# Final step unrolled with the output stage folded into it, the row stream moved to later positions, and the step-boundary work on the vector engine reordered

A Trainium2 kernel in raw Bass, reviewed for correctness before it was run.

## The reference

~~~python
import numpy as np
import jax
import jax.numpy as jnp
def _softmax(x, axis=-1):
    return jax.nn.softmax(x, axis=axis)
def _gelu(x):
    return jax.nn.gelu(x, approximate=True)
def _silu(x):
    return jax.nn.silu(x)
def _sigmoid(x):
    return jax.nn.sigmoid(x)
def _layernorm(x, axis=-1, eps=1e-05):
    m = jnp.mean(x, axis=axis, keepdims=True)
    v = jnp.var(x, axis=axis, keepdims=True)
    return (x - m) / jnp.sqrt(v + eps)
def _scatter_add(tgt, idx, src, axis=0):
    return tgt.at[idx].add(src)
def _segment_sum(src, seg, n):
    return jax.ops.segment_sum(src, seg, n)
kernel_name = 'mk_adj_preln_d1_adj_r2_d2340b'
def setup_inputs(seed: int=0):
    np.random.seed(seed)
    _w = jnp.asarray
    def _rec_inputs():
        import jax
        import jax.numpy as jnp
        _gk = jax.random.key(seed)
        x = -0.0005207 + 1.001 * jax.random.normal(jax.random.fold_in(_gk, 1), (8192, 128), jnp.float32)
        _a = jax.random.bernoulli(jax.random.fold_in(_gk, 2), 0.000244141, (8192, 8192))
        _a = jnp.logical_or(_a, jnp.swapaxes(_a, -1, -2))
        _a = jnp.logical_or(_a, jnp.eye(8192, dtype=bool))
        _af = _a.astype(jnp.float32)
        _af = _af * jax.random.uniform(jax.random.fold_in(_gk, 3), (8192, 8192), jnp.float32, 0.05, 1)
        adj = _af
        return (x, adj)
    x, adj = _rec_inputs()
    def _L0_gnn_setup():
        import jax, jax.numpy as jnp
        import numpy as np
        N = 4096
        D_IN = 128
        D_OUT = 128
        key = jax.random.key(seed)
        k1, k2, k3 = jax.random.split(key, 3)
        x = jax.random.normal(k1, (N, D_IN), dtype=jnp.float32)
        adj = jax.random.uniform(k2, (N, N), dtype=jnp.float32)
        W = jax.random.normal(k3, (D_OUT, D_IN), dtype=jnp.float32) * (1.0 / np.sqrt(D_IN))
        return {'x': x, 'adj': adj, 'W': W}
    _L0_gnn_all = _L0_gnn_setup()
    _L0_gnn_in = {k: v for k, v in _L0_gnn_all.items() if k in ('W',)}
    del _L0_gnn_all
    return {'x': x, 'adj': adj, 'L0_gnn_W': _L0_gnn_in['W']}
def reference(x, adj, L0_gnn_W):
    import jax
    import jax.numpy as jnp
    def _L0_gnn_ref(x, adj, W):
        import jax, jax.numpy as jnp
        import numpy as np
        N = 4096
        D_IN = 128
        D_OUT = 128
        A_hat = adj + jnp.eye(adj.shape[0], dtype=adj.dtype)
        d_inv_sqrt = jnp.sum(A_hat, axis=1) ** (-0.5)
        A_norm = d_inv_sqrt[:, None] * A_hat * d_inv_sqrt[None, :]
        support = x @ W.T
        out = A_norm @ support
        return jax.nn.relu(out)
    h = jnp.maximum(_layernorm(x, axis=-1), 0.0)
    x = x + _L0_gnn_ref(h, adj, L0_gnn_W)
    return x
_drawn_inputs = setup_inputs
def setup_inputs(seed=0):
    import zlib
    import numpy as np
    out = dict(_drawn_inputs(seed))
    spreads = {}
    factors = {}
    for name, (base, spread) in spreads.items():
        noise = np.random.default_rng([zlib.crc32(name.encode()), seed]).standard_normal(out[name].shape)
        drawn = base * np.exp(spread * noise) if base else spread * noise
        out[name] = jnp.asarray(drawn.astype(out[name].dtype))
    for name, factor in factors.items():
        out[name] = (out[name] * factor).astype(out[name].dtype)
    return out
~~~

## The kernel before

This version passed the check below.

~~~python
import concourse.bass as bass
from concourse import mybir
from contextlib import ExitStack
F32 = mybir.dt.float32
F32R = mybir.dt.float32r
ALU = mybir.AluOpType
ACT = mybir.ActivationFunctionType
AX = mybir.AxisListType
def gnn_kernel(nc: bass.Bass, x: bass.AP, adj: bass.AP, w: bass.AP, out: bass.AP):
    P = 128
    N, D = x.shape
    G = 512
    NB = N // G
    R = G // P
    NT = N // P
    VU = 4
    GROUPS = NB // VU
    XC = 4
    TX = NT // XC
    EPS = 1e-5
    CHAIN_X = TX + 5
    CHAIN_D = 1 + R
    adj_v = adj.rearrange("(i r p) j -> i p r j", r=R, p=P)
    x_v = x.rearrange("(t p) f -> p t f", p=P)
    out_v = out.rearrange("(t p) f -> p t f", p=P)
    ctx = ExitStack()
    with ctx:
        def sb(name, shape, dt=F32):
            return ctx.enter_context(nc.sbuf_tensor(name, shape, dt))
        def pb(name, shape):
            return ctx.enter_context(nc.psum_tensor(name, shape, F32))
        def sem(name):
            return ctx.enter_context(nc.semaphore(name))
        ident = sb("ident", [P, P])
        w_sb = sb("w_sb", [D, D])
        wT = sb("wT", [D, D])
        support = sb("support", [P, NT, D])
        acc = sb("acc", [D, N])
        col = [sb(f"col{i}", [P, R, G]) for i in range(VU)]
        row = [sb(f"row{i}", [P, R, G]) for i in range(VU)]
        hi = [sb(f"hi{i}", [P, 2 * G], F32R) for i in range(4)]
        lo = [sb(f"lo{i}", [P, 2 * G], F32R) for i in range(4)]
        s_hi = [sb(f"s_hi{i}", [P, R, D], F32R) for i in range(2)]
        s_lo = [sb(f"s_lo{i}", [P, R, D], F32R) for i in range(2)]
        part = sb("part", [P, NT, NB])
        total = sb("total", [P, R])
        power = sb("power", [P, TX])
        root = sb("root", [P, R])
        dinv = sb("dinv", [P, NT])
        stats = sb("stats", [P, NT, 6])
        mean2 = sb("mean2", [P, NT])
        gap = sb("gap", [P, NT])
        var = sb("var", [P, NT])
        rstd = sb("rstd", [P, NT])
        shift = sb("shift", [P, NT])
        h = [sb(f"h{i}", [P, R, D]) for i in range(2)]
        hT = [sb(f"hT{i}", [D, R * P]) for i in range(2)]
        unread = [h[0].rearrange("p r d -> p (r d)"), h[1].rearrange("p r d -> p (r d)"), hT[0], hT[1]]
        fin = [sb(f"fin{i}", [D, G]) for i in range(2)]
        y = [sb(f"y{i}", [P, R, D]) for i in range(2)]
        xin = [sb(f"xin{i}", [P, R, D]) for i in range(2)]
        o = [sb(f"o{i}", [P, R, D]) for i in range(2)]
        tp = [pb(f"tp{i}", [P, 2 * G]) for i in range(2)]
        prod = [pb(f"prod{i}", [P, G]) for i in range(2)]
        pre = [pb(f"pre{i}", [P, G]) for i in range(2)]
        ld_w, ident_ok, wT_ps, wT_ok = sem("ld_w"), sem("ident_ok"), sem("wT_ps"), sem("wT_ok")
        ld_x = [sem(f"ld_x{i}") for i in range(XC)]
        ld_col = [sem(f"ld_col{i}") for i in range(VU)]
        ld_row = [sem(f"ld_row{i}") for i in range(VU)]
        stats_chain, stats_ok = sem("stats_chain"), sem("stats_ok")
        var_ok, rstd_ok, total_ok, root_ok = sem("var_ok"), sem("rstd_ok"), sem("total_ok"), sem("root_ok")
        h_ok, hT_ps, hT_ok, sup_ps, sup_ok = sem("h_ok"), sem("hT_ps"), sem("hT_ok"), sem("sup_ps"), sem("sup_ok")
        row_done = sem("row_done")
        tp_done, hi_done, lo_done = sem("tp_done"), sem("hi_done"), sem("lo_done")
        used = sem("used")
        bank_free = sem("bank_free")
        degree_chain, s_ready = sem("degree_chain"), sem("s_ready")
        fin_ok, back_done, t_ok, y_ok, o_ok = sem("fin_ok"), sem("back_done"), sem("t_ok"), sem("y_ok"), sem("o_ok")
        ld_xin = [sem(f"ld_xin{i}") for i in range(2)]
        st_out = [sem(f"st_out{i}") for i in range(2)]
        passed = {e: sem(f"passed_{e}") for e in ("sp", "act", "dve", "pool")}
        block = ctx.enter_context(nc.Block())
        def stand(eng, name):
            eng.sem_inc(passed[name], 1)
        def later(k, g, c, ahead):
            g, c = g + (c + ahead) // VU, (c + ahead) % VU
            return (k + 1, g - GROUPS, c) if isinstance(g, int) and g >= GROUPS else (k, g, c)
        def target(k, g, c):
            return (k + 1 + g * VU + c) & (NB - 1)
        def within(value, least, most):
            return value if isinstance(value, int) else value.with_bounds(min_val=least, max_val=most)
        def either(eng, a, b, then, otherwise):
            if isinstance(b, int) and (b <= 0 or isinstance(a, int)):
                if b > 0 and a < b:
                    then()
                elif otherwise is not None:
                    otherwise()
                return
            with eng.If(a < b):
                then()
            if otherwise is not None:
                with eng.Else():
                    otherwise()
        def groups(eng, body):
            with eng.Fori(0, NB // 2 - 1) as k2:
                for par in range(2):
                    k = k2 * 2 + par
                    with eng.Fori(0, GROUPS - 1) as g:
                        body(k, par, g, False, False)
                    body(k, par, GROUPS - 1, True, False)
            for par in range(2):
                k = NB - 2 + par
                with eng.Fori(0, GROUPS - 1) as g:
                    body(k, par, g, False, False)
                body(k, par, GROUPS - 1, True, par == 1)
        @block.sync
        def _(sp):
            def load_row(i, j, c):
                sp.dma_start(row[c][:], adj_v[bass.ds(i, 1), :, :, bass.ds(j * G, G)]
                             .rearrange("a p r c -> (a p) r c")).then_inc(ld_row[c], 16)
            def load_col(k, g, c):
                i = target(k, g, c)
                sp.dma_start(col[c][:], adj_v[bass.ds(i, 1), :, :, bass.ds(k * G, G)]
                             .rearrange("a p r c -> (a p) r c")).then_inc(ld_col[c], 16)
            sp.dma_start(w_sb[:], w).then_inc(ld_w, 16)
            assert XC == VU
            for q in range(XC):
                sp.dma_start(support[:, q * TX:(q + 1) * TX, :], x_v[:, q * TX:(q + 1) * TX, :]).then_inc(ld_x[q], 16)
                load_row(0, q, q)
            with sp.Fori(1, GROUPS) as g:
                for c in range(VU):
                    sp.wait_ge(row_done, (g - 1) * VU + c + 1)
                    stand(sp, "sp")
                    load_row(0, g * VU + c, c)
            for c in range(VU):
                load_col(0, 0, c)
                sp.wait_ge(row_done, NB - VU + c + 1)
                load_row(1, 1 + c, c)
            def body(k, par, g, step_end, end):
                for c in range(VU):
                    v = k * NB + g * VU + c
                    if not end:
                        sp.wait_ge(lo_done, 2 * v + 2)
                        stand(sp, "sp")
                        load_col(*later(k, g, c, VU))
                        kr, gr, _ = later(k, g, c, VU)
                        j = gr * VU + c
                        sp.wait_ge(row_done, v + NB + 1)
                        stand(sp, "sp")
                        either(sp, j, NB - 1 - kr,
                               lambda: load_row(within(kr + 1, 1, NB - 1), within(kr + 1 + j, 1, NB - 1), c),
                               lambda: sp.sem_inc(ld_row[c], 16))
            groups(sp, body)
            def load_xin(i, c):
                sp.dma_start(xin[c][:], x_v[:, bass.ds(i * R, R), :]).then_inc(ld_xin[c], 16)
            load_xin(0, 0)
            load_xin(1, 1)
            with sp.Fori(0, NB // 2 - 1) as m:
                for c in range(2):
                    i = 2 * m + c
                    sp.wait_ge(o_ok, i + 1)
                    stand(sp, "sp")
                    sp.dma_start(out_v[:, bass.ds(i * R, R), :], o[c][:]).then_inc(st_out[c], 16)
                    load_xin(i + 2, c)
            for c in range(2):
                i = NB - 2 + c
                sp.wait_ge(o_ok, i + 1)
                sp.dma_start(out_v[:, i * R:(i + 1) * R, :], o[c][:]).then_inc(st_out[c], 16)
            for c in range(2):
                sp.wait_ge(st_out[c], 16 * NB // 2)
        @block.gpsimd
        def _(pool):
            nc.gpsimd.memset(ident[:], 0.0).then_inc(ident_ok, 1)
            pool.wait_ge(ident_ok, 1)
            nc.gpsimd.affine_select(out=ident[:], in_=ident[:], compare_op=ALU.not_equal, fill=1.0, base=0,
                                    pattern=[[-1, P]], channel_multiplier=1).then_inc(ident_ok, 1)
            nc.gpsimd.memset(power[:], -0.5).then_inc(ident_ok, 1)
            pool.wait_ge(ident_ok, 3)
            for q in range(XC):
                pool.wait_ge(var_ok, q + 1)
                ts = slice(q * TX, (q + 1) * TX)
                nc.gpsimd.tensor_tensor(rstd[:, ts], var[:, ts], power[:], ALU.pow).then_inc(rstd_ok, 1)
            with pool.Fori(0, NB) as k:
                pool.wait_ge(total_ok, k + 1)
                stand(pool, "pool")
                nc.gpsimd.tensor_tensor(root[:], total[:], power[:, :R], ALU.pow).then_inc(root_ok, 1)
            pool.wait_ge(bank_free, 2 + NB * NB)
            for c in range(2):
                nc.gpsimd.tensor_copy(fin[c][:], acc[:, c * G:(c + 1) * G]).then_inc(fin_ok, 1)
            with pool.Fori(1, NB // 2) as m:
                for c in range(2):
                    pool.wait_ge(t_ok, 2 * m + c - 1)
                    nc.gpsimd.tensor_copy(fin[c][:], acc[:, bass.ds((2 * m + c) * G, G)]).then_inc(fin_ok, 1)
        @block.tensor
        def _(pe):
            pe.sem_inc(used, 4)
            pe.wait_ge(ident_ok, 2)
            pe.wait_ge(ld_w, 16)
            nc.tensor.transpose(prod[0][:, :D], w_sb[:], ident[:]).then_inc(wT_ps, 1)
            def h_transpose(b, c):
                pe.wait_ge(h_ok, R * (b + 1))
                for r in range(R):
                    ins = nc.tensor.transpose(pre[0][:, r * P:(r + 1) * P], h[c][:, r, :], ident[:])
                ins.then_inc(hT_ps, 1)
            def h_product(b, c):
                pe.wait_ge(hT_ok, b + 1)
                for r in range(R):
                    ins = nc.tensor.matmul(pre[1][:, r * D:(r + 1) * D], hT[c][:, r * P:(r + 1) * P], wT[:],
                                           start=True, stop=True)
                ins.then_inc(sup_ps, 1)
            pe.wait_ge(wT_ok, 1)
            h_transpose(0, 0)
            h_product(0, 0)
            h_transpose(1, 1)
            with pe.Fori(0, NB // 2 - 1) as m:
                for c in (1, 0):
                    b = 2 * m + 2 - c
                    pe.wait_ge(sup_ok, b)
                    h_product(b, c)
                    h_transpose(b + 1, 1 - c)
            pe.wait_ge(sup_ok, NB - 1)
            h_product(NB - 1, 1)
            def transposes(k, g, c, half):
                if half == 0:
                    pe.wait_ge(ld_col[c], 16 * (k * GROUPS + g + 1))
                for jj in range(2):
                    j = 2 * half + jj
                    for r in range(R):
                        ins = nc.tensor.transpose(tp[half][:, jj * G + r * P:jj * G + (r + 1) * P],
                                                  col[c][:, r, j * P:(j + 1) * P], ident[:])
                ins.then_inc(tp_done, 1)
            transposes(0, 0, 0, 0)
            transposes(0, 0, 0, 1)
            def body(k, par, g, step_end, end):
                for c in range(VU):
                    v = k * NB + g * VU + c
                    for half in range(2):
                        pe.wait_ge(lo_done, 2 * v + half + 1)
                        if not (end and c == VU - 1):
                            transposes(*later(k, g, c, 1), half)
                        if half == 0:
                            pe.wait_ge(bank_free, v + 1)
                            if c == 0:
                                pe.wait_ge(s_ready, k + 1)
                        a = (2 * c + half) % 4
                        for jj in range(2):
                            j = 2 * half + jj
                            at = slice(jj * G, (jj + 1) * G)
                            for n, (s, m) in enumerate(((s_hi, hi), (s_lo, hi), (s_hi, lo))):
                                ins = nc.tensor.matmul(prod[c % 2][:], s[par][:, j, :], m[a][:, at],
                                                       start=(j == 0 and n == 0), stop=(j == R - 1 and n == 2))
                        ins.then_inc(used, 1)
            groups(pe, body)
            with pe.Fori(0, NB // 2) as m:
                for c in range(2):
                    pe.wait_ge(fin_ok, 2 * m + c + 1)
                    for r in range(R):
                        ins = nc.tensor.transpose(prod[c][:, r * D:(r + 1) * D], fin[c][:, r * P:(r + 1) * P], ident[:])
                    ins.then_inc(back_done, 1)
        @block.scalar
        def _(act):
            def row_sums(i, j, c):
                for r in range(R):
                    ins = nc.scalar.activation(row[c][:, r, :], row[c][:, r, :], ACT.Copy,
                                               accum_out=part[:, bass.ds(i * R + r, 1), bass.ds(j, 1)]
                                               .rearrange("p a b -> p (a b)"))
                return ins
            def layernorm(b, c):
                act.wait_ge(stats_ok, b // (TX // R) + 1)
                for r in range(R):
                    t = b * R + r
                    nc.scalar.activation(h[c][:, r, :], support[:, bass.ds(t, 1), :].rearrange("p a f -> p (a f)"),
                                         ACT.Relu, bias=shift[:, bass.ds(t, 1)],
                                         scale=rstd[:, bass.ds(t, 1)]).then_inc(h_ok, 1)
            def first_sums(g, c):
                act.wait_ge(ld_row[c], 16 * (g + 1))
                row_sums(0, g * VU + c, c).then_inc(row_done, 1)
            for c in range(VU):
                if c >= 2:
                    act.wait_ge(hT_ps, c - 1)
                layernorm(c, c % 2)
                first_sums(0, c)
            with act.Fori(1, GROUPS) as g:
                for c in range(VU):
                    act.wait_ge(hT_ps, g * VU + c - 1)
                    layernorm(g * VU + c, c % 2)
                    first_sums(g, c)
            def block_sums(k, g, c):
                i = target(k, g, c)
                act.wait_ge(ld_col[c], 16 * (k * GROUPS + g + 1))
                stand(act, "act")
                def sums():
                    for r in range(R // 2, R):
                        nc.scalar.activation(unread[c % 2 * 2 + r - R // 2][:], col[c][:, r, :], ACT.Copy,
                                             accum_out=part[:, bass.ds(i * R + r, 1), bass.ds(k, 1)]
                                             .rearrange("p a b -> p (a b)"))
                either(act, g * VU + c, NB - 1 - k, sums, None)
            act.wait_ge(sup_ps, NB)
            def body(k, par, g, step_end, end):
                for c in range(VU):
                    s = g * VU + c
                    v = k * NB + s
                    for half in range(2):
                        q = 2 * v + half
                        act.wait_ge(used, q + 1)
                        act.wait_ge(tp_done, q + 1)
                        nc.scalar.activation(hi[(2 * c + half) % 4][:], tp[half][:], ACT.Copy).then_inc(hi_done, 1)
                        if half == 0:
                            block_sums(k, g, c)
                    act.wait_ge(ld_row[c], 16 * (GROUPS * (k + 1) + g + 1))
                    stand(act, "act")
                    either(act, s, NB - 1 - k,
                           lambda: row_sums(within(k + 1, 1, NB - 1), within(k + 1 + s, 1, NB - 1), c)
                           .then_inc(row_done, 1),
                           lambda: nc.scalar.activation(row[c][:, 0, 0:1], row[c][:, 0, 0:1], ACT.Copy)
                           .then_inc(row_done, 1))
            groups(act, body)
            with act.Fori(0, NB // 2) as m:
                for c in range(2):
                    i = 2 * m + c
                    act.wait_ge(t_ok, i + 1)
                    for r in range(R):
                        ins = nc.scalar.activation(y[c][:, r, :], y[c][:, r, :], ACT.Relu,
                                                   scale=dinv[:, bass.ds(i * R + r, 1)])
                    ins.then_inc(y_ok, 1)
        @block.vector
        def _(dve):
            for n in range(2):
                nc.vector.memset(acc[:, n * (N // 2):(n + 1) * (N // 2)], 0.0).then_inc(bank_free, 1)
            dve.wait_ge(wT_ps, 1)
            nc.vector.tensor_copy(wT[:], prod[0][:, :D]).then_inc(wT_ok, 1)
            for q in range(XC):
                dve.wait_ge(ld_x[q], 16)
                done = q * CHAIN_X
                with dve.Fori(q * TX, (q + 1) * TX) as t:
                    nc.vector.bn_stats(stats[:, bass.ds(t, 1), :].rearrange("p a s -> p (a s)"),
                                       support[:, bass.ds(t, 1), :].rearrange("p a f -> p (a f)")).then_inc(stats_chain, 1)
                dve.wait_ge(stats_chain, done + TX)
                ts = slice(q * TX, (q + 1) * TX)
                even, odd = stats[:, ts, 0:3], stats[:, ts, 3:6]
                nc.vector.tensor_tensor(mean2[:, ts], even[:, :, 1], odd[:, :, 1], ALU.add).then_inc(stats_chain, 1)
                nc.vector.tensor_tensor(gap[:, ts], even[:, :, 1], odd[:, :, 1], ALU.subtract).then_inc(stats_chain, 1)
                nc.vector.tensor_tensor(var[:, ts], even[:, :, 2], odd[:, :, 2], ALU.add).then_inc(stats_chain, 1)
                dve.wait_ge(stats_chain, done + TX + 2)
                nc.vector.scalar_tensor_tensor(out=gap[:, ts], in0=gap[:, ts], scalar=D / 4, in1=gap[:, ts],
                                               op0=ALU.mult, op1=ALU.mult).then_inc(stats_chain, 1)
                dve.wait_ge(stats_chain, done + TX + 4)
                nc.vector.tensor_tensor(var[:, ts], var[:, ts], gap[:, ts], ALU.add).then_inc(stats_chain, 1)
                dve.wait_ge(stats_chain, done + CHAIN_X)
                nc.vector.tensor_scalar(var[:, ts], var[:, ts], 1 / D, EPS, ALU.mult, ALU.add).then_inc(var_ok, 1)
                dve.wait_ge(rstd_ok, q + 1)
                nc.vector.scalar_tensor_tensor(out=shift[:, ts], in0=mean2[:, ts], scalar=-0.5, in1=rstd[:, ts],
                                               op0=ALU.mult, op1=ALU.mult).then_inc(stats_ok, 1)
            def hT_out(b, c):
                dve.wait_ge(hT_ps, b + 1)
                nc.vector.tensor_copy(hT[c][:], pre[0][:]).then_inc(hT_ok, 1)
            def support_out(b):
                dve.wait_ge(sup_ps, b + 1)
                nc.vector.tensor_copy(support[:, bass.ds(b * R, R), :].rearrange("p a f -> p (a f)"),
                                      pre[1][:]).then_inc(sup_ok, 1)
            hT_out(0, 0)
            with dve.Fori(0, NB // 2 - 1) as m:
                for c in (1, 0):
                    b = 2 * m + 2 - c
                    hT_out(b, c)
                    support_out(b - 1)
            hT_out(NB - 1, 1)
            support_out(NB - 2)
            support_out(NB - 1)
            def scale_support(i, par):
                done = i * CHAIN_D
                nc.vector.tensor_reduce(total[:], part[:, bass.ds(i * R, R), :], AX.X, ALU.add).then_inc(degree_chain, 1)
                dve.wait_ge(degree_chain, done + 1)
                nc.vector.tensor_scalar(total[:], total[:], 1.0, None, ALU.add).then_inc(total_ok, 1)
                dve.wait_ge(root_ok, i + 1)
                nc.vector.tensor_copy(dinv[:, bass.ds(i * R, R)], root[:])
                for r in range(R):
                    nc.vector.tensor_scalar(s_hi[par][:, r, :],
                                            support[:, bass.ds(i * R + r, 1), :].rearrange("p a f -> p (a f)"),
                                            root[:, r:r + 1], None, ALU.mult).then_inc(degree_chain, 1)
                for r in range(R):
                    dve.wait_ge(degree_chain, done + 2 + r)
                    ins = nc.vector.scalar_tensor_tensor(
                        out=s_lo[par][:, r, :],
                        in0=support[:, bass.ds(i * R + r, 1), :].rearrange("p a f -> p (a f)"),
                        scalar=root[:, r:r + 1], in1=s_hi[par][:, r, :].bitcast(F32),
                        op0=ALU.mult, op1=ALU.subtract)
                ins.then_inc(s_ready, 1)
            def block_sums(k, g, c):
                i = target(k, g, c)
                dve.wait_ge(ld_col[c], 16 * (k * GROUPS + g + 1))
                stand(dve, "dve")
                either(dve, g * VU + c, NB - 1 - k, lambda: nc.vector.tensor_reduce(
                    part[:, bass.ds(i * R, R // 2), bass.ds(k, 1)].rearrange("p r a -> p (r a)"),
                    col[c][:, 0:R // 2, :], AX.X, ALU.add), None)
            def remainder(k, g, c, half):
                dve.wait_ge(hi_done, 2 * (k * NB + g * VU + c) + half + 1)
                a = (2 * c + half) % 4
                nc.vector.tensor_tensor(lo[a][:], tp[half][:], hi[a][:].bitcast(F32), ALU.subtract).then_inc(lo_done, 1)
            dve.wait_ge(row_done, NB)
            scale_support(0, 0)
            remainder(0, 0, 0, 0)
            block_sums(0, 0, 0)
            remainder(0, 0, 0, 1)
            def body(k, par, g, step_end, end):
                for c in range(VU):
                    v = k * NB + g * VU + c
                    if step_end and not end and c == VU - 1:
                        dve.wait_ge(row_done, (NB - 1) * k + 2 * NB - 1)
                        scale_support(k + 1, 1 - par)
                    if not (end and c == VU - 1):
                        following = later(k, g, c, 1)
                        remainder(*following, 0)
                        block_sums(*following)
                        remainder(*following, 1)
                    i = target(k, g, c)
                    dve.wait_ge(used, 4 + 2 * v + 2)
                    nc.vector.tensor_tensor(acc[:, bass.ds(i * G, G)], prod[c % 2][:], acc[:, bass.ds(i * G, G)],
                                            ALU.add).then_inc(bank_free, 1)
            groups(dve, body)
            def result(m, c):
                i = 2 * m + c
                dve.wait_ge(back_done, i + 1)
                for r in range(R):
                    t = i * R + r
                    ins = nc.vector.scalar_tensor_tensor(
                        out=y[c][:, r, :], in0=support[:, bass.ds(t, 1), :].rearrange("p a f -> p (a f)"),
                        scalar=dinv[:, bass.ds(t, 1)], in1=prod[c][:, r * D:(r + 1) * D],
                        op0=ALU.mult, op1=ALU.add)
                ins.then_inc(t_ok, 1)
                dve.wait_ge(y_ok, i + 1)
                dve.wait_ge(ld_xin[c], 16 * (m + 1))
                if not isinstance(m, int):
                    dve.wait_ge(st_out[c], 16 * m)
                nc.vector.tensor_tensor(o[c][:], y[c][:], xin[c][:], ALU.add).then_inc(o_ok, 1)
            for c in range(2):
                result(0, c)
            with dve.Fori(1, NB // 2) as m:
                for c in range(2):
                    result(m, c)
_INS = ['x', 'adj', 'L0_gnn_W']
_OUTS = [((8192, 128), 'float32')]
def kernel(**inputs):
    import numpy as _np
    import concourse.bacc as _bacc
    from concourse import mybir as _mybir
    from concourse.bass_utils import run_bass_kernel_spmd as _run
    nc = _bacc.Bacc("TRN2", target_bir_lowering=False, num_devices=1)
    arrays, args = {}, []
    for name in _INS:
        a = _np.ascontiguousarray(inputs[name])
        arrays[f"in_{name}_dram"] = a
        args.append(nc.dram_tensor(f"in_{name}_dram", a.shape, _mybir.dt.from_np(a.dtype), kind="ExternalInput").ap())
    for i, (shape, dtype) in enumerate(_OUTS):
        dt = _mybir.dt.from_np(_np.dtype(dtype))
        args.append(nc.dram_tensor(f"out_{i}_dram", shape, dt, kind="ExternalOutput").ap())
    gnn_kernel(nc, *args)
    r = _run(nc, [arrays], core_ids=[0])
    got = tuple(r.results[0][f"out_{i}_dram"] for i in range(len(_OUTS)))
    return got[0]
~~~

## The change

The change hides the output tail under the last column step. Step 15 is unrolled so that each finished row block is transposed back, combined, passed through ReLU, added to x and stored while the next block is still being multiplied, with gpsimd taking over the final add and its DMAs. The row stream for the next degree now fills positions s = k..14 of step k. At a step boundary the vector engine starts the degree total early, does one remainder while gpsimd computes the power, and defers the block sum until the tensor engine has been fed.

~~~diff
--- before.py
+++ after.py
@@ -84,36 +84,43 @@
             eng.sem_inc(passed[name], 1)
         def later(k, g, c, ahead):
             g, c = g + (c + ahead) // VU, (c + ahead) % VU
             return (k + 1, g - GROUPS, c) if isinstance(g, int) and g >= GROUPS else (k, g, c)
+        def is_last(k):
+            return isinstance(k, int) and k == NB - 1
         def target(k, g, c):
             return (k + 1 + g * VU + c) & (NB - 1)
         def within(value, least, most):
             return value if isinstance(value, int) else value.with_bounds(min_val=least, max_val=most)
-        def either(eng, a, b, then, otherwise):
-            if isinstance(b, int) and (b <= 0 or isinstance(a, int)):
-                if b > 0 and a < b:
-                    then()
-                elif otherwise is not None:
-                    otherwise()
+        def either(eng, condition, then, otherwise):
+            if isinstance(condition, bool):
+                chosen = then if condition else otherwise
+                if chosen is not None:
+                    chosen()
                 return
-            with eng.If(a < b):
+            with eng.If(condition):
                 then()
             if otherwise is not None:
                 with eng.Else():
                     otherwise()
+        def summed(k, g, c):
+            return not is_last(k) and g * VU + c < NB - 1 - k
+        def in_row_stream(k, g, c):
+            if is_last(k) or (isinstance(g, int) and g * VU + c == NB - 1):
+                return False
+            return k < g * VU + c + 1
         def groups(eng, body):
             with eng.Fori(0, NB // 2 - 1) as k2:
                 for par in range(2):
                     k = k2 * 2 + par
                     with eng.Fori(0, GROUPS - 1) as g:
-                        body(k, par, g, False, False)
-                    body(k, par, GROUPS - 1, True, False)
-            for par in range(2):
-                k = NB - 2 + par
-                with eng.Fori(0, GROUPS - 1) as g:
-                    body(k, par, g, False, False)
-                body(k, par, GROUPS - 1, True, par == 1)
+                        body(k, par, g, False)
+                    body(k, par, GROUPS - 1, True)
+            with eng.Fori(0, GROUPS - 1) as g:
+                body(NB - 2, 0, g, False)
+            body(NB - 2, 0, GROUPS - 1, True)
+            for g in range(GROUPS):
+                body(NB - 1, 1, g, g == GROUPS - 1)
         @block.sync
         def _(sp):
             def load_row(i, j, c):
                 sp.dma_start(row[c][:], adj_v[bass.ds(i, 1), :, :, bass.ds(j * G, G)]
@@ -135,40 +142,24 @@
             for c in range(VU):
                 load_col(0, 0, c)
                 sp.wait_ge(row_done, NB - VU + c + 1)
                 load_row(1, 1 + c, c)
-            def body(k, par, g, step_end, end):
+            def body(k, par, g, step_end):
+                end = is_last(k) and step_end
                 for c in range(VU):
                     v = k * NB + g * VU + c
                     if not end:
                         sp.wait_ge(lo_done, 2 * v + 2)
                         stand(sp, "sp")
                         load_col(*later(k, g, c, VU))
                         kr, gr, _ = later(k, g, c, VU)
-                        j = gr * VU + c
+                        j = gr * VU + c + 1
                         sp.wait_ge(row_done, v + NB + 1)
                         stand(sp, "sp")
-                        either(sp, j, NB - 1 - kr,
-                               lambda: load_row(within(kr + 1, 1, NB - 1), within(kr + 1 + j, 1, NB - 1), c),
+                        either(sp, in_row_stream(kr, gr, c),
+                               lambda: load_row(within(kr + 1, 1, NB - 1), within(j, 1, NB - 1), c),
                                lambda: sp.sem_inc(ld_row[c], 16))
             groups(sp, body)
-            def load_xin(i, c):
-                sp.dma_start(xin[c][:], x_v[:, bass.ds(i * R, R), :]).then_inc(ld_xin[c], 16)
-            load_xin(0, 0)
-            load_xin(1, 1)
-            with sp.Fori(0, NB // 2 - 1) as m:
-                for c in range(2):
-                    i = 2 * m + c
-                    sp.wait_ge(o_ok, i + 1)
-                    stand(sp, "sp")
-                    sp.dma_start(out_v[:, bass.ds(i * R, R), :], o[c][:]).then_inc(st_out[c], 16)
-                    load_xin(i + 2, c)
-            for c in range(2):
-                i = NB - 2 + c
-                sp.wait_ge(o_ok, i + 1)
-                sp.dma_start(out_v[:, i * R:(i + 1) * R, :], o[c][:]).then_inc(st_out[c], 16)
-            for c in range(2):
-                sp.wait_ge(st_out[c], 16 * NB // 2)
         @block.gpsimd
         def _(pool):
             nc.gpsimd.memset(ident[:], 0.0).then_inc(ident_ok, 1)
             pool.wait_ge(ident_ok, 1)
@@ -183,15 +174,35 @@
             with pool.Fori(0, NB) as k:
                 pool.wait_ge(total_ok, k + 1)
                 stand(pool, "pool")
                 nc.gpsimd.tensor_tensor(root[:], total[:], power[:, :R], ALU.pow).then_inc(root_ok, 1)
-            pool.wait_ge(bank_free, 2 + NB * NB)
+            def load_xin(i, c):
+                pool.dma_start(xin[c][:], x_v[:, bass.ds(i * R, R), :]).then_inc(ld_xin[c], 16)
+            def finish(m, c):
+                i = 2 * m + c
+                pool.wait_ge(ld_xin[c], 16 * (m + 1))
+                if not isinstance(m, int):
+                    pool.wait_ge(st_out[c], 16 * m)
+                pool.wait_ge(y_ok, i + 1)
+                nc.gpsimd.tensor_tensor(o[c][:], y[c][:], xin[c][:], ALU.add).then_inc(o_ok, 1)
+                pool.wait_ge(o_ok, i + 1)
+                stand(pool, "pool")
+                pool.dma_start(out_v[:, bass.ds(i * R, R), :], o[c][:]).then_inc(st_out[c], 16)
             for c in range(2):
-                nc.gpsimd.tensor_copy(fin[c][:], acc[:, c * G:(c + 1) * G]).then_inc(fin_ok, 1)
-            with pool.Fori(1, NB // 2) as m:
+                load_xin(c, c)
+            for c in range(2):
+                finish(0, c)
+                load_xin(2 + c, c)
+            with pool.Fori(1, NB // 2 - 1) as m:
                 for c in range(2):
-                    pool.wait_ge(t_ok, 2 * m + c - 1)
-                    nc.gpsimd.tensor_copy(fin[c][:], acc[:, bass.ds((2 * m + c) * G, G)]).then_inc(fin_ok, 1)
+                    finish(m, c)
+                    load_xin(2 * m + 2 + c, c)
+            m = NB // 2 - 1
+            for c in range(2):
+                pool.wait_ge(st_out[c], 16 * m)
+                finish(m, c)
+            for c in range(2):
+                pool.wait_ge(st_out[c], 16 * NB // 2)
         @block.tensor
         def _(pe):
             pe.sem_inc(used, 4)
             pe.wait_ge(ident_ok, 2)
@@ -228,19 +239,31 @@
                     for r in range(R):
                         ins = nc.tensor.transpose(tp[half][:, jj * G + r * P:jj * G + (r + 1) * P],
                                                   col[c][:, r, j * P:(j + 1) * P], ident[:])
                 ins.then_inc(tp_done, 1)
+            def rows_back(i):
+                c = i % 2
+                pe.wait_ge(fin_ok, i + 1)
+                if i >= 2:
+                    pe.wait_ge(t_ok, i - 1)
+                for r in range(R):
+                    ins = nc.tensor.transpose(pre[c][:, r * D:(r + 1) * D], fin[c][:, r * P:(r + 1) * P], ident[:])
+                ins.then_inc(back_done, 1)
             transposes(0, 0, 0, 0)
             transposes(0, 0, 0, 1)
-            def body(k, par, g, step_end, end):
+            def body(k, par, g, step_end):
+                end = is_last(k) and step_end
                 for c in range(VU):
                     v = k * NB + g * VU + c
                     for half in range(2):
                         pe.wait_ge(lo_done, 2 * v + half + 1)
                         if not (end and c == VU - 1):
                             transposes(*later(k, g, c, 1), half)
                         if half == 0:
-                            pe.wait_ge(bank_free, v + 1)
+                            if is_last(k) and g * VU + c >= 2:
+                                pe.wait_ge(fin_ok, g * VU + c - 1)
+                            else:
+                                pe.wait_ge(bank_free, v + 1)
                             if c == 0:
                                 pe.wait_ge(s_ready, k + 1)
                         a = (2 * c + half) % 4
                         for jj in range(2):
@@ -249,15 +272,12 @@
                             for n, (s, m) in enumerate(((s_hi, hi), (s_lo, hi), (s_hi, lo))):
                                 ins = nc.tensor.matmul(prod[c % 2][:], s[par][:, j, :], m[a][:, at],
                                                        start=(j == 0 and n == 0), stop=(j == R - 1 and n == 2))
                         ins.then_inc(used, 1)
+                        if is_last(k) and half == 0 and v > NB * (NB - 1):
+                            rows_back(g * VU + c - 1)
             groups(pe, body)
-            with pe.Fori(0, NB // 2) as m:
-                for c in range(2):
-                    pe.wait_ge(fin_ok, 2 * m + c + 1)
-                    for r in range(R):
-                        ins = nc.tensor.transpose(prod[c][:, r * D:(r + 1) * D], fin[c][:, r * P:(r + 1) * P], ident[:])
-                    ins.then_inc(back_done, 1)
+            rows_back(NB - 1)
         @block.scalar
         def _(act):
             def row_sums(i, j, c):
                 for r in range(R):
@@ -293,11 +313,18 @@
                     for r in range(R // 2, R):
                         nc.scalar.activation(unread[c % 2 * 2 + r - R // 2][:], col[c][:, r, :], ACT.Copy,
                                              accum_out=part[:, bass.ds(i * R + r, 1), bass.ds(k, 1)]
                                              .rearrange("p a b -> p (a b)"))
-                either(act, g * VU + c, NB - 1 - k, sums, None)
+                either(act, summed(k, g, c), sums, None)
+            def relu(i):
+                act.wait_ge(t_ok, i + 1)
+                for r in range(R):
+                    ins = nc.scalar.activation(y[i % 2][:, r, :], y[i % 2][:, r, :], ACT.Relu,
+                                               scale=dinv[:, i * R + r:i * R + r + 1])
+                ins.then_inc(y_ok, 1)
             act.wait_ge(sup_ps, NB)
-            def body(k, par, g, step_end, end):
+            def body(k, par, g, step_end):
+                end = is_last(k) and step_end
                 for c in range(VU):
                     s = g * VU + c
                     v = k * NB + s
                     for half in range(2):
@@ -306,24 +333,22 @@
                         act.wait_ge(tp_done, q + 1)
                         nc.scalar.activation(hi[(2 * c + half) % 4][:], tp[half][:], ACT.Copy).then_inc(hi_done, 1)
                         if half == 0:
                             block_sums(k, g, c)
+                    if is_last(k):
+                        if s >= 3:
+                            relu(s - 3)
+                        continue
                     act.wait_ge(ld_row[c], 16 * (GROUPS * (k + 1) + g + 1))
                     stand(act, "act")
-                    either(act, s, NB - 1 - k,
-                           lambda: row_sums(within(k + 1, 1, NB - 1), within(k + 1 + s, 1, NB - 1), c)
+                    either(act, in_row_stream(k, g, c),
+                           lambda: row_sums(within(k + 1, 1, NB - 1), within(s + 1, 1, NB - 1), c)
                            .then_inc(row_done, 1),
                            lambda: nc.scalar.activation(row[c][:, 0, 0:1], row[c][:, 0, 0:1], ACT.Copy)
                            .then_inc(row_done, 1))
             groups(act, body)
-            with act.Fori(0, NB // 2) as m:
-                for c in range(2):
-                    i = 2 * m + c
-                    act.wait_ge(t_ok, i + 1)
-                    for r in range(R):
-                        ins = nc.scalar.activation(y[c][:, r, :], y[c][:, r, :], ACT.Relu,
-                                                   scale=dinv[:, bass.ds(i * R + r, 1)])
-                    ins.then_inc(y_ok, 1)
+            for i in range(NB - 3, NB):
+                relu(i)
         @block.vector
         def _(dve):
             for n in range(2):
                 nc.vector.memset(acc[:, n * (N // 2):(n + 1) * (N // 2)], 0.0).then_inc(bank_free, 1)
@@ -366,21 +391,21 @@
                     support_out(b - 1)
             hT_out(NB - 1, 1)
             support_out(NB - 2)
             support_out(NB - 1)
+            def add_totals(i):
+                nc.vector.tensor_reduce(total[:], part[:, bass.ds(i * R, R), :], AX.X, ALU.add).then_inc(degree_chain, 1)
+                dve.wait_ge(degree_chain, i * CHAIN_D + 1)
+                nc.vector.tensor_scalar(total[:], total[:], 1.0, None, ALU.add).then_inc(total_ok, 1)
             def scale_support(i, par):
-                done = i * CHAIN_D
-                nc.vector.tensor_reduce(total[:], part[:, bass.ds(i * R, R), :], AX.X, ALU.add).then_inc(degree_chain, 1)
-                dve.wait_ge(degree_chain, done + 1)
-                nc.vector.tensor_scalar(total[:], total[:], 1.0, None, ALU.add).then_inc(total_ok, 1)
                 dve.wait_ge(root_ok, i + 1)
                 nc.vector.tensor_copy(dinv[:, bass.ds(i * R, R)], root[:])
                 for r in range(R):
                     nc.vector.tensor_scalar(s_hi[par][:, r, :],
                                             support[:, bass.ds(i * R + r, 1), :].rearrange("p a f -> p (a f)"),
                                             root[:, r:r + 1], None, ALU.mult).then_inc(degree_chain, 1)
                 for r in range(R):
-                    dve.wait_ge(degree_chain, done + 2 + r)
+                    dve.wait_ge(degree_chain, i * CHAIN_D + 2 + r)
                     ins = nc.vector.scalar_tensor_tensor(
                         out=s_lo[par][:, r, :],
                         in0=support[:, bass.ds(i * R + r, 1), :].rearrange("p a f -> p (a f)"),
                         scalar=root[:, r:r + 1], in1=s_hi[par][:, r, :].bitcast(F32),
@@ -389,56 +414,61 @@
             def block_sums(k, g, c):
                 i = target(k, g, c)
                 dve.wait_ge(ld_col[c], 16 * (k * GROUPS + g + 1))
                 stand(dve, "dve")
-                either(dve, g * VU + c, NB - 1 - k, lambda: nc.vector.tensor_reduce(
+                either(dve, summed(k, g, c), lambda: nc.vector.tensor_reduce(
                     part[:, bass.ds(i * R, R // 2), bass.ds(k, 1)].rearrange("p r a -> p (r a)"),
                     col[c][:, 0:R // 2, :], AX.X, ALU.add), None)
             def remainder(k, g, c, half):
                 dve.wait_ge(hi_done, 2 * (k * NB + g * VU + c) + half + 1)
                 a = (2 * c + half) % 4
                 nc.vector.tensor_tensor(lo[a][:], tp[half][:], hi[a][:].bitcast(F32), ALU.subtract).then_inc(lo_done, 1)
+            def combine(i):
+                c = i % 2
+                dve.wait_ge(back_done, i + 1)
+                if i >= 2:
+                    dve.wait_ge(o_ok, i - 1)
+                for r in range(R):
+                    t = i * R + r
+                    ins = nc.vector.scalar_tensor_tensor(
+                        out=y[c][:, r, :], in0=support[:, t, :], scalar=dinv[:, t:t + 1],
+                        in1=pre[c][:, r * D:(r + 1) * D], op0=ALU.mult, op1=ALU.add)
+                ins.then_inc(t_ok, 1)
             dve.wait_ge(row_done, NB)
+            add_totals(0)
             scale_support(0, 0)
             remainder(0, 0, 0, 0)
             block_sums(0, 0, 0)
             remainder(0, 0, 0, 1)
-            def body(k, par, g, step_end, end):
+            def body(k, par, g, step_end):
+                end = is_last(k) and step_end
                 for c in range(VU):
                     v = k * NB + g * VU + c
-                    if step_end and not end and c == VU - 1:
-                        dve.wait_ge(row_done, (NB - 1) * k + 2 * NB - 1)
-                        scale_support(k + 1, 1 - par)
+                    step_ends = step_end and not end and c == VU - 1
+                    if step_ends:
+                        dve.wait_ge(row_done, NB * k + 2 * NB - 1)
+                        add_totals(k + 1)
                     if not (end and c == VU - 1):
                         following = later(k, g, c, 1)
                         remainder(*following, 0)
-                        block_sums(*following)
-                        remainder(*following, 1)
+                        if step_ends:
+                            scale_support(k + 1, 1 - par)
+                            remainder(*following, 1)
+                            block_sums(*following)
+                        else:
+                            block_sums(*following)
+                            remainder(*following, 1)
                     i = target(k, g, c)
                     dve.wait_ge(used, 4 + 2 * v + 2)
-                    nc.vector.tensor_tensor(acc[:, bass.ds(i * G, G)], prod[c % 2][:], acc[:, bass.ds(i * G, G)],
-                                            ALU.add).then_inc(bank_free, 1)
+                    rows = acc[:, bass.ds(i * G, G)]
+                    if is_last(k):
+                        nc.vector.tensor_tensor(fin[c % 2][:], prod[c % 2][:], rows, ALU.add).then_inc(fin_ok, 1)
+                        if i >= 1:
+                            combine(i - 1)
+                    else:
+                        nc.vector.tensor_tensor(rows, prod[c % 2][:], rows, ALU.add).then_inc(bank_free, 1)
             groups(dve, body)
-            def result(m, c):
-                i = 2 * m + c
-                dve.wait_ge(back_done, i + 1)
-                for r in range(R):
-                    t = i * R + r
-                    ins = nc.vector.scalar_tensor_tensor(
-                        out=y[c][:, r, :], in0=support[:, bass.ds(t, 1), :].rearrange("p a f -> p (a f)"),
-                        scalar=dinv[:, bass.ds(t, 1)], in1=prod[c][:, r * D:(r + 1) * D],
-                        op0=ALU.mult, op1=ALU.add)
-                ins.then_inc(t_ok, 1)
-                dve.wait_ge(y_ok, i + 1)
-                dve.wait_ge(ld_xin[c], 16 * (m + 1))
-                if not isinstance(m, int):
-                    dve.wait_ge(st_out[c], 16 * m)
-                nc.vector.tensor_tensor(o[c][:], y[c][:], xin[c][:], ALU.add).then_inc(o_ok, 1)
-            for c in range(2):
-                result(0, c)
-            with dve.Fori(1, NB // 2) as m:
-                for c in range(2):
-                    result(m, c)
+            combine(NB - 1)
 _INS = ['x', 'adj', 'L0_gnn_W']
 _OUTS = [((8192, 128), 'float32')]
 def kernel(**inputs):
     import numpy as _np
~~~

## The check

The check is the build for the chip, then a run in the instruction-level simulator with its race detector on. The run must end, and the outputs must be finite and agree with the reference within bounds. The ways it can end:

A. it passes
B. a data race: two accesses to the same memory (SBUF, PSUM or DRAM) that nothing orders, a PSUM bank conflict among them
C. a semaphore race: a wait that different increments can meet, or an increment or clear that is not ordered with a wait and can change what the wait sees
D. deadlock or hang: instructions wait on each other for ever, whether the build finds the cycle, the simulator stops, or the run times out
E. NaN or inf turns up in an output or on the way
F. wrong values: finite, but they differ from the reference by more than the check allows
G. a read of memory that was never written or still holds another tile's data, or an access out of bounds
H. the build refuses the kernel: no space, an operand or instruction that the hardware rules do not allow, or a check of the builder such as low-precision accumulation
I. the chip stops the program with an error

## The review, before the run

Constants: NB = 16, GROUPS = VU = 4, R = 4. Visit v = 16k + s.

**`col[c]` reuse (least trusted place).** SP refills `col[c]` after one wait only: `sp.wait_ge(lo_done, 2 * v + 2)`, then `load_col(*later(k, g, c, VU))`. That wait must therefore cover every reader of the block.
- PE's transposes are covered, because `remainder` consumes their result.
- ACT's `block_sums` is covered. It sits between the two `hi` copies, so it precedes the second `hi_done` and hence the second `lo_done`.
- DVE's `block_sums` was covered because it ran before `remainder(..., 1)`.

At a step end the new DVE order is `remainder(*following, 1)` and then `block_sums(*following)`.
- Take k = 0: `following` is (1, 0, 0), v = 16. The second remainder raises `lo_done` to 34.
- SP at (1, 0, 0) waits for exactly 34 and starts the DMA of block (1, 1, 0) into all of `col[0]`.
- DVE only then issues the `tensor_reduce` over `col[0][:, 0:2, :]`. `summed(1, 0, 0)` is 0 < 14, so the read does happen.
- The later `row_done` wait on SP comes after `load_col`, and `stand` only increments a counter. The Trainium skill's DMA page says the SDMA engines wait on no semaphore themselves, so SP's wait is the whole protection.

This read and this write are unordered, and the pattern recurs at the boundaries k = 0..13. HBM latency may keep the values right, but an ordering check should report it.

**Row stream indices.** ACT is right: s = k..14 covers blocks j = k+1..15, and s = 15 has an integer g, so it takes the dummy branch. On SP, `later` returns `g + 1` as a register. The guard `isinstance(g, int) and g * VU + c == NB - 1` is therefore skipped at g = 2, c = 3, and `j` is 16 although `within` declares 15. For k < 14 the load runs into the following rows inside `adj`. At k = 14 it reads 512 elements past the tensor's end. The block is never summed, so the sums stay right, but this is a second fault.

**`row_done` counts.** First sums give 16 and steps 0..14 give 240, total 256. In step 15 ACT executes `continue` before any `row_done` increment. SP still runs `sp.wait_ge(row_done, v + NB + 1)`: at v = 240 that is 257, which never arrives. SP stops after loading (15, 1, 0), and PE then waits for `ld_col[1]` for ever. This is a third fault, reached only in the last step.

**DVE degree wait.** `NB * k + 2 * NB - 1` = 16k + 31 covers visits through s = 14, the last real row sum. Safe.

**`total`, `root`, `degree_chain`.** `add_totals` gives 1 increment and `scale_support` 4, matching `CHAIN_D` = 5. `total` is rewritten only after the previous `root_ok` wait. Safe.

**`prod` in step 15.** s = 0 and 1 wait for `bank_free` 241 and 242, and 2 + 240 exist. For s ≥ 2, `fin_ok` ≥ s − 1 proves that bank s − 2 was read. Safe.

**`fin`, `pre`, `y`.** `combine(i)` waits for `back_done`, which protects `fin[i % 2]` before write i + 2. `rows_back` waits for `t_ok` i − 1 before reusing `pre`. `combine` waits for `o_ok` i − 1 before reusing `y`. The PE, DVE, ACT and gpsimd order in the tail has no cycle of its own.

**gpsimd tail.** `o[c]` is rewritten after `st_out[c]` reaches 16m. `xin[c]` is reloaded after `o_ok`. Both final stores are awaited. Safe.

**Build.** PSUM stays at eight banks and SBUF is unchanged. `either` now receives a bool or a register condition, and `14 < register` relies on reflected comparison, which the old code already used. Numerics are unchanged apart from where the last addition lands.

**Order of failure.** The `col[0]` conflict appears at the first step boundary, the access past the tensor at k = 14, the stall at k = 15.

Chances: A 2%, B 67%, C 3%, D 14%, E 1%, F 2%, G 9%, H 1%, I 1%.

Forecast: B.

## The result

The version failed with a data race.

~~~text
RaceCondition: Single-core race (core 0)
WRITE(col0) without proper synchronization with prior op READ(col0) which is DVE instruction #214, but this WRITE is only synchronized with DVE instructions through #213. The current op is SDMA packets on HWDGE queue of SP (qSPDynamicHW) engines 0,1,2,3,4,5,6,7,8,9,10,11,12,13,14,15 (#57 on engine 0).
Prior Instruction I-6193 : DVE TensorReduce out=[dt.float32@part_set:R[DVE_tmp_6204][[1024, 128], [16, 2]]] in=[dt.float32@col0_set:[[2048, 128], [512, 2], [1, 512]]] op=AluOpType.add axis=AxisListType.X 
Current Instruction I-489 :  SP DMACopy out=[dt.float32@col0_set:[[2048, 128], [512, 4], [1, 512]], R64[SP_bcreg0_lo:SP_bcreg0_hi]] in=[dt.float32@in_adj_dram_set:R[SP_tmp_487][[8192, 128], [1048576, 4], [1, 512]], R64[SP_bcreg0_lo:SP_bcreg0_hi]] queue=qSPDynamicHW mode=Copy oob_is_err=True cce_op=AluOpType.bypass single_packet=False ant_dge_precooked=True  update:S[ld_col0]+=16
~~~

## The repair

A later version passed the same check. Against the failing version:

~~~diff
--- before.py
+++ after.py
@@ -107,7 +107,7 @@
         def in_row_stream(k, g, c):
             if is_last(k) or (isinstance(g, int) and g * VU + c == NB - 1):
                 return False
-            return k < g * VU + c + 1
+            return k < ((g * VU + c + 1) & (NB - 1))
         def groups(eng, body):
             with eng.Fori(0, NB // 2 - 1) as k2:
                 for par in range(2):
@@ -152,6 +152,8 @@
                         stand(sp, "sp")
                         load_col(*later(k, g, c, VU))
                         kr, gr, _ = later(k, g, c, VU)
+                        if is_last(kr):
+                            continue
                         j = gr * VU + c + 1
                         sp.wait_ge(row_done, v + NB + 1)
                         stand(sp, "sp")
@@ -452,11 +454,8 @@
                         remainder(*following, 0)
                         if step_ends:
                             scale_support(k + 1, 1 - par)
-                            remainder(*following, 1)
-                            block_sums(*following)
-                        else:
-                            block_sums(*following)
-                            remainder(*following, 1)
+                        block_sums(*following)
+                        remainder(*following, 1)
                     i = target(k, g, c)
                     dve.wait_ge(used, 4 + 2 * v + 2)
                     rows = acc[:, bass.ds(i * G, G)]
~~~

## Which parts matter

Each of these was run through the same check:

- only the part of the repair at lines 110 to 110 (from `return k < g * VU + c + 1`) of the failing version: failed with a data race, as before
- only the part of the repair at lines 155 to 155 (from `j = gr * VU + c + 1`) of the failing version: failed with a data race, as before
- the repair without its part at lines 155 to 155 (from `j = gr * VU + c + 1`) of the failing version: deadlocked ("DeadlockException: Deadlock detected! / simulate(): machine quiescent with 24 timeline(s) still parked — deadlock: /   core 0 I-1097: parked on SemWait { wait: SyncWait { sync_type: semaphore, id: 138, ant_name: Some("y_ok"), wait_mode: sem_ge_reg, wait_value: None, wait_reg: Some("Pool_tmp_1094") }, receive_overhead_ns: 35 }")
- the repair without its part at lines 455 to 459 (from `remainder(*following, 1)`) of the failing version: failed with a data race, as before

## Why

**The fault.** SP refills a column buffer after one wait, `sp.wait_ge(lo_done, 2 * v + 2)`, and then runs `load_col(*later(k, g, c, VU))`. Any DVE read of `col[c]` must therefore come before the second `remainder` of that block, because that instruction raises `lo_done`. The new branch for `step_ends` issues `remainder(*following, 1)` and then `block_sums(*following)`. The `tensor_reduce` over `col[c][:, 0:R // 2, :]` thus comes after the increment that releases the buffer.

**The count.** DVE instructions, waits and semaphore steps left out:
- 3 at the start, 4 × 23 for the statistics, and 32 copies of `hT` and `support`: 127.
- `add_totals(0)` 2 and `scale_support(0, 0)` 9: 138. The block before the loop, 3: 141.
- Step 0, visits 0 to 13, 4 each: 197. Visit 14 has no block sum, 3: 200.
- Visit 15: `add_totals(1)` 2, `remainder(1, 0, 0, 0)` 1, `scale_support` 9: 212. Then `remainder(1, 0, 0, 1)` is #213 and `block_sums(1, 0, 0)` is #214.

These are the tool's two numbers. #213 is the 34th `remainder`, so it raises `lo_done` to 34. SP waits for 34 at visit v = 16, then loads block (1, 1, 0) into `col[0]`. Nothing makes it wait for #214. The tool's line "this WRITE is only synchronized with DVE instructions through #213" says the same. SP's next wait, on `row_done`, comes after the load.

**What cures it.** The part at lines 455 to 459 puts `block_sums(*following)` back before `remainder(*following, 1)` in both cases and leaves `scale_support` where it was. The read then precedes the increment that SP waits for, so the order is real and the check is not merely silenced. The runs agree. Without this part the race stays. With the parts at 110 and 455 but not 155, the run gets past the race and deadlocks. With the part at 110 alone, or the part at 155 alone, the run still ends in a data race. The part at 455 was not run alone.

**The other two parts repair other faults.**

Line 155 removes a deadlock. `row_done` reaches 16 + 15 × 16 = 256, and ACT runs `continue` in step 15 before its increment. At v = 240 SP loads (15, 1, 0) and parks on `row_done` 257, before the load of (15, 1, 1) that stands at v = 241. PE, at s = 4, needs that block for its next transposes and parks on `ld_col[1]`. ACT, at s = 5, parks on `tp_done`, before `relu(2)`. Only `relu(0)` and `relu(1)` have run, so `y_ok` is 2. Pool, in its register loop at m = 1, c = 0, waits for 3. This agrees with the message, which shows Pool parked on `y_ok` with a register value.

Line 110 masks the index in the comparison, so that position 15 tests `k < 0` and issues no load. Before it, a register `g` at position 15 led to a load with `j` = 16, although `within` declares 15. SP issues such a load at v = 11, before the race, and the run went on: for block row 1 the address is still inside `adj`. For block row 15 it passes the end of the tensor by 512 elements. No run leaves out this part alone, so whether the check would object to it is not settled.

The packet number "#57 on engine 0" was not derived. The trip of the DMA rests on the `lo_done` count.

## On a chip

It could do harm: the DMA may overwrite `col[0]` while the reduce still reads it, which would put wrong row sums into `part`, hence wrong degrees and wrong outputs with no error. The Trainium skill's DMA page says the DMA engines wait on no semaphore themselves and gives about 0.6 µs to the first byte for HWDGE, while its VectorE page keeps `tensor_reduce` at one element per cycle, so 1024 elements per partition take about 1.07 µs and the two can overlap. Whether they do in practice is not run.

## The review in hindsight

The review was right in letter and place. The deciding step was to start from SP's single wait and ask which readers of `col[c]` it covers, engine by engine: "That wait must therefore cover every reader of the block." That showed the DVE block sum moved behind the increment, with `lo_done` 34 and v = 16 as the numbers. The tool's #213 and #214 fall on exactly those two instructions.

Its third fault, SP waiting for `row_done` 257 when only 256 increments exist, was confirmed by the run without the part at line 155. Its second fault, `j` = 16 with a register `g`, matches the part at line 110, but no run isolates what the check would say to it. Its order of failure put the race first, as happened. No real flaw in the argument was found.

## What to carry to other kernels

When instructions on one engine are reordered for speed, list every semaphore increment that moved past a read or write, and ask which buffer that increment releases on another engine. An increment attached to one instruction says nothing about a later reader on the same engine. When a loop is given a shortcut such as `continue`, count the increments it skips against every wait that still expects them: here 256 stood against a wait for 257. Several faults can stand in one change, and the run reports only the first.
